# A change to a kernel

A Trainium2 kernel in raw Bass. Each change is traced through the code before it is run; then its result is given, and at the end why.

## The inputs

From the reference program:

~~~python
kernel_name = 'mk_perceiver_d2_seqx_r4_086a09'
~~~

The reference program's inputs, by name, type and shape:

~~~text
x: float32 [4, 256, 256]
ctx_1024: float32 [4, 4096, 256]
_lenS2: int32 [4]
L0_xattn_ln_gamma: float32 [256]
L0_xattn_ln_beta: float32 [256]
L0_xattn_w_q: float32 [256, 1024]
L0_xattn_w_kv: float32 [256, 2048]
L0_xattn_w_out: float32 [1024, 256]
L0_xattn_b_out: float32 [256]
L0_xattn_gate: float32 [1]
L0_attn_w_qkv: float32 [256, 768]
L0_attn_b_qkv: float32 [768]
L0_attn_w_out: float32 [256, 256]
L0_attn_b_out: float32 [256]
L0_ffn_w1s: float32 [256, 1024]
L0_ffn_w2s: float32 [256, 1024]
L0_ffn_w3s: float32 [1024, 256]
L0_ffn_W1: float32 [8, 256, 1024]
L0_ffn_W2: float32 [8, 256, 1024]
L0_ffn_W3: float32 [8, 1024, 256]
L0_ffn_Wg: float32 [256, 8]
L1_xattn_Wq: float32 [256, 256]
L1_xattn_Wk: float32 [256, 256]
L1_xattn_Wv: float32 [256, 256]
L1_xattn_Wo: float32 [256, 256]
L1_attn_W_qkv: float32 [256, 768]
L1_attn_W_proj: float32 [256, 256]
L1_attn_b_proj: float32 [256]
L1_attn_lambda_q1: float32 [8]
L1_attn_lambda_k1: float32 [8]
L1_attn_lambda_q2: float32 [8]
L1_attn_lambda_k2: float32 [8]
L1_attn_subln_w: float32 [16]
L1_ffn_gate_w: float32 [32, 256]
L1_ffn_e_bias: float32 [32]
L1_ffn_up_w: float32 [32, 128, 256]
L1_ffn_down_w: float32 [32, 256, 128]
L1_ffn_shared_up_w: float32 [512, 256]
L1_ffn_shared_down_w: float32 [256, 512]
~~~

## The kernel

This version passes the check below. Parts that the changes do not touch are left out, as marked.

~~~python
from contextlib import ExitStack
import numpy as np
import concourse.bass as bass
from concourse import mybir
F32 = mybir.dt.float32
F32R = mybir.dt.float32r
I32 = mybir.dt.int32
ALU = mybir.AluOpType
ACT = mybir.ActivationFunctionType
AX = mybir.AxisListType
P = 128
B = 4
SQ = 256
SK = 4096
D = 256
KD = D // P
TOK = B * SQ
NT = TOK // P
EPS = 1e-5
class Scope:
# ... lines 21 to 24 left out
    def ps(self, name, shape, dt=F32):
        return self.stack.enter_context(self.nc.psum_tensor(f"{self.prefix}_{name}", shape, dt))
    def sem(self, name, ahead=0):
        handle = self.nc.alloc_semaphore(name=f"{self.prefix}_{name}")
        if self.start + ahead:
            self.nc.gpsimd.sem_inc(handle, self.start + ahead)
        return handle
def normalize_and_transpose(nc, name, x, xT, ident, affine=None, twice=False, rows=None):
    with nc.cleanup_on_exit(), ExitStack() as stack:
# ... lines 34 to 43 left out
        pt = [s.ps(f"pt{i}", [P, 512]) for i in range(2)]
# ... lines 45 to 59 left out
        def _(dve):
            for n in range(norms):
# ... lines 62 to 82 left out
                last = n == norms - 1
                for t in range(NT):
                    dve.tensor_scalar(xn[:, t, :], src[:, t, :], mv[:, t, 0:1], rfin[:, t:t + 1],
                                      ALU.subtract, ALU.mult).then_inc(xn_ready if last and affine is None else normed, 1)
                if last and affine is not None:
# ... lines 88 to 96 left out
        def _(pe):
            for t in range(NT):
# ... lines 99 to 101 left out
                for k in range(KD):
                    ins = pe.transpose(pt[t % 2][:, k * P:(k + 1) * P], xn[:, t, k * P:(k + 1) * P], ident[:, :])
                ins.then_inc(transposed, 1)
        @block.scalar
        def _(act):
# ... lines 107 to 109 left out
            for t in range(NT):
                act.wait_ge(transposed, t + 1)
                act.activation(xT[:, :, t * P:(t + 1) * P], pt[t % 2][:, 0:D].rearrange("p (k n) -> p k n", k=KD),
                               ACT.Copy).then_inc(evacuated, 1)
def project_queries(nc, name, w, xT, inner, scale, q_high, q_low):
    blocks = inner // P
    halves = TOK // 512
    with nc.cleanup_on_exit(), ExitStack() as stack:
# ... lines 118 to 122 left out
        pq = [s.ps(f"pq{i}", [P, 512]) for i in range(2)]
# ... lines 124 to 131 left out
        units = [(m, h) for m in range(blocks) for h in range(halves)]
        @block.sync
        def _(sp):
            sp.dma_start(wq[:, :, :], w.rearrange("(k p) n -> p k n", p=P)).then_inc(w_in, 16)
            for n, (m, h) in enumerate(units):
                rows, cols = slice(m * P, (m + 1) * P), slice(h * 512, (h + 1) * 512)
                sp.wait_ge(high_ready, n + 1)
                sp.dma_start(q_high[rows, cols], high[n % 2][:, :].bitcast(F32)).then_inc(high_out[n % 2], 16)
                sp.wait_ge(low_ready, n + 1)
                sp.dma_start(q_low[rows, cols], low[n % 2][:, :].bitcast(F32)).then_inc(low_out[n % 2], 16)
            for i in range(2):
                sp.wait_ge(high_out[i], 16 * len(units) // 2)
                sp.wait_ge(low_out[i], 16 * len(units) // 2)
        @block.tensor
        def _(pe):
            pe.wait_ge(w_in, 16)
            for n, (m, h) in enumerate(units):
# ... lines 149 to 155 left out
        def _(act):
            for n in range(len(units)):
# ... lines 158 to 160 left out
                act.activation(qs[n % 2][:, :], pq[n % 2][:, :], ACT.Copy, scale=scale).then_inc(q_scaled, 1)
# ... lines 162 to 164 left out
                act.activation(high[n % 2][:, :], qs[n % 2][:, :], ACT.Copy).then_inc(high_ready, 1)
        @block.vector
        def _(dve):
            for n in range(len(units)):
# ... lines 169 to 173 left out
PAIRS = 8
CH = SK // P
CG = SK // 512
UN = CH // 2
RING = 4
def wide_attention(nc, ctxT, w_kv, q_high, q_low, ctx_split, w_split, o_out, ident, ones):
    DH = 64
    G = B * PAIRS
    QUADS = G // 2
    R = 8
    SS = CH // 4
    LAST = SS * G
    BANKS = 4
    SUMS = CH - 1
    BLOCKS = B * CG
    with nc.cleanup_on_exit(), ExitStack() as stack:
# ... lines 190 to 194 left out
        w_k = [s.sb(f"w_k{i}", [P, 2, KD, P], F32R) for i in range(2)]
        w_v = s.sb("w_v", [P, 2, KD, 2 * P], F32R)
        keys_high = [s.sb(f"keys_high{i}", [P, SK], F32R) for i in range(2)]
        keys_low = [s.sb(f"keys_low{i}", [P, SK], F32R) for i in range(2)]
# ... lines 199 to 203 left out
        qh = [s.sb(f"qh{i}", [P, SQ], F32R) for i in range(3)]
        ql = [s.sb(f"ql{i}", [P, SQ], F32R) for i in range(3)]
        m_wide = s.sb("m_wide", [P, 2 * SQ])
        m_neg = s.sb("m_neg", [P, 4, P])
        mx = s.sb("mx", [P, 2, 2, CG])
        mrow = s.sb("mrow", [P, 4])
        o_raw = s.sb("o_raw", [P, 2 * SQ])
        rden = s.sb("rden", [P, SQ])
        o_sb = s.sb("o_sb", [P, SQ])
# ... lines 213 to 220 stand in the diff
        high_ready, low_ready = s.sem("high_ready"), s.sem("low_ready")
        k_ctx_in = [s.sem(f"k_ctx_in{i}") for i in range(2)]
        v_ctx_in = [s.sem(f"v_ctx_in{i}") for i in range(2)]
        wk_in, wv_in, q_in = [s.sem(f"wk_in{i}") for i in range(2)], s.sem("wv_in"), [s.sem(f"q_in{i}") for i in range(3)]
# ... lines 225 to 227 left out
        w_stored = [s.sem(f"w_stored{i}") for i in range(2)]
        opened = s.sem("opened")
        kproj_done, kh_ready, kl_ready = (s.sem(n) for n in ("kproj_done", "kh_ready", "kl_ready"))
        vproj_done, v_ready = s.sem("vproj_done"), s.sem("v_ready")
# ... lines 232 to 255 stand in the diff
        def _(sp):
            def split_of(i):
                return w_split[i * P:(i + 1) * P, :].rearrange("p (a k j n) -> p (a k) j n", a=2, k=KD, j=2)
            def weights_stored(pair):
                n = (pair - 1) % PAIRS
                sp.wait_ge(w_stored[n % 2], 16 * (n // 2 + 1))
            def key_weights(g):
                weights_stored(g % PAIRS)
                if g >= 2:
                    sp.wait_ge(kproj_done, (g - 1) * CG)
                sp.dma_start(w_k[g % 2][:, :, :, :].rearrange("p a k n -> p (a k) n").bitcast(F32), split_of(g % PAIRS)[:, :, 0, :]
                             ).then_inc(wk_in[g % 2], 16)
# ... lines 268 to 274 left out
            def queries(g):
                if g >= 3:
                    sp.wait_ge(s_ready, (g - 2) * CH)
                rows, cols = slice(g % PAIRS * P, (g % PAIRS + 1) * P), slice(g // PAIRS * SQ, (g // PAIRS + 1) * SQ)
                sp.dma_start(qh[g % 3][:, :].bitcast(F32), q_high[rows, cols]).then_inc(q_in[g % 3], 16)
                sp.dma_start(ql[g % 3][:, :].bitcast(F32), q_low[rows, cols]).then_inc(q_in[g % 3], 16)
            def fetch(n):
                if n >= 2:
                    sp.wait_ge(low_ready, n - 1)
                sp.dma_start(land[n % 2][:, :, :], ctxT[n // CG:n // CG + 1, :, n % CG * 512:(n % CG + 1) * 512]
                             .rearrange("o (k p) n -> p (o k) n", p=P)).then_inc(land_in[n % 2], 16)
# ... lines 286 to 293 left out
            def key_context(kb):
                if kb >= CG + 2:
                    sp.wait_ge(kproj_done, kb - 1)
                sp.dma_start(k_ctx[kb % 2][:, :, :, :].rearrange("p a k n -> p (a k n)").bitcast(F32),
                             split_block(kb // (CG * PAIRS) * CG + kb % CG)).then_inc(k_ctx_in[kb % 2], 16)
# ... lines 299 to 303 left out
            def leave(a):
                sp.wait_ge(o_ready, a + 1)
                sp.dma_start(o_out[a * P:(a + 1) * P, :], o_sb[:, :]).then_inc(o_stored, 16)
            fetch(0)
            sp.dma_start(k_land, w_kv[:, 0:P].rearrange("(k p) n -> p k n", p=P)).then_inc(first_in, 16)
            sp.dma_start(v_land, w_kv[:, PAIRS * P:(PAIRS + 2) * P].rearrange("(k p) n -> p k n", p=P)).then_inc(first_in, 16)
            fetch(1)
            queries(0)
            for k in range(CG):
                if k + 2 < CG + 2:
                    fetch(k + 2)
                store(k)
                if k == 3:
                    queries(1)
                    key_weights(1)
                if k == 5:
                    key_context(CG)
                if k == 6:
                    key_context(CG + 1)
            key_weights(2)
            queries(2)
# ... lines 325 to 350 stand in the diff
        def _(pe):
            def open_banks():
                pe.wait_ge(v_ready, 2 * CG)
# ... lines 354 to 360 stand in the diff
                    pe.wait_ge(high_ready, k + 1)
# ... lines 362 to 378 stand in the diff
            def project_values(q, hb, bank):
                vb = CG * q + hb // 2
                if q == 0:
                    source = stage[vb % 2]
                    if hb == 0:
                        pe.wait_ge(first_ready, 2)
                    if hb >= BANKS:
                        pe.wait_ge(v_ready, hb - BANKS + 1)
                else:
                    source = v_ctx[vb % 2]
                    pe.wait_ge(v_ctx_in[vb % 2], 16 * ((vb - CG) // 2 + 1))
                    if hb == 0:
                        pe.wait_ge(wv_in, 32 * q)
                for i in range(2):
                    cols = slice((hb % 2 * 2 + i) * P, (hb % 2 * 2 + i + 1) * P)
                    n = 0
                    for c in range(KD):
                        for part, of in ((0, 0), (1, 0), (0, 1)):
                            ins = pe.matmul(bank[:, i * 256:(i + 1) * 256], source[:, of, c, cols], w_v[:, part, c, :],
# ... lines 398 to 412 stand in the diff
                pe.wait_ge(neg_ready, g + 1)
# ... lines 414 to 427 stand in the diff
                        ins = pe.matmul(ps_o[h * DH:(h + 1) * DH, 0:SQ], values[:, c, col:col + DH],
# ... lines 429 to 434 stand in the diff
                                    start=True, stop=True)
                ins.then_inc(den_done, 1)
            def scores(t):
                a, c = t // (2 * SS), t % (2 * SS) * 2
                if c == 0:
                    pe.wait_ge(kl_ready, CG * (a + 1))
                pe.wait_ge(init_done, 2 * t + 2)
                for i in range(2):
                    cols = slice((c + i) * P, (c + i + 1) * P)
                    for n, (of, q) in enumerate(((keys_low, qh), (keys_high, qh), (keys_high, ql))):
                        for h in range(2):
                            r = slice(h * DH, (h + 1) * DH)
                            ins = pe.matmul(ps_s[(2 * t + h) % BANKS][:, i * SQ:(i + 1) * SQ], of[a % 2][r, cols], q[a % 3][r, :],
# ... lines 448 to 492 stand in the diff
                act.wait_ge(land_in[n % 2], 16 * (n // 2 + 1))
                if n >= 2:
                    act.wait_ge(stored[n % 2], 16 * (n // 2))
                if 2 <= n < CG + 2:
# ... lines 497 to 513 stand in the diff
                act.wait_ge(wide_ready, n // CH + 1)
                if n >= BANKS:
                    act.wait_ge(exp_done, n - BANKS + 1)
                else:
                    act.wait_ge(opened, 1)
                of_head = m_wide[:, n % 2 * SQ:(n % 2 + 1) * SQ].unsqueeze(1).to_broadcast([P, 2, SQ])
                act.activation(ps_s[n % BANKS][:, :].rearrange("p (c n) -> p c n", c=2), of_head, ACT.Copy).then_inc(init_done, 1)
            def exponents(n):
                act.wait_ge(s_ready, n + 1)
                c, h = n // 2 * 2, n % 2
                if c >= R:
                    act.wait_ge(pv_done, (c - R) // 4 + 1)
                    act.wait_ge(summed, sums_through(c + 1 - R))
                act.activation(probs[:, c % R:c % R + 2, h * SQ:(h + 1) * SQ], ps_s[n % BANKS][:, :].rearrange("p (c n) -> p c n", c=2),
                               ACT.Exp).then_inc(exp_done, 1)
# ... lines 529 to 556 stand in the diff
        def _(dve):
            def split_low(n):
                dve.wait_ge(high_ready, n + 1)
                if n >= 2:
# ... lines 561 to 563 left out
            def split_first_weights():
                dve.wait_ge(first_in, 32)
                dve.tensor_copy(w_k[0][:, 0, :, :], k_land).then_inc(first_high, 1)
                dve.tensor_copy(w_v[:, 0, :, :], v_land).then_inc(first_high, 1)
                dve.wait_ge(first_high, 1)
# ... lines 569 to 605 stand in the diff
                if a:
                    dve.wait_ge(o_stored, 16 * a)
                dve.tensor_tensor(o_sb[:, :], o_raw[:, 0:SQ], rden[:, :], ALU.mult).then_inc(o_ready, 1)
            split_low(0)
# ... lines 610 to 647 stand in the diff
                a, c = n // CH, n % CH
                to = acc[a % 2]
                pool.wait_ge(exp_done, n // 2 * 2 + 2)
                if c == 0:
                    return
                if c == 1:
                    if a >= 2:
                        pool.wait_ge(den_done, a - 1)
# ... lines 656 to 685 left out
            for n in range(G * CH):
                add(n)
def project_out(nc, name, oT, inner, w, x, bias=None, gate=None):
    blocks = inner // P
    in_dram = len(oT.shape) == 2
    with nc.cleanup_on_exit(), ExitStack() as stack:
# ... lines 692 to 698 left out
        pp = [s.ps(f"pp{i}", [P, 512]) for i in range(2)]
# ... lines 700 to 753 left out
def narrow_attention(nc, ctx_split, w_k, w_v, lens, q_high, q_low, k_rows, edges, o_out, ident, consts):
# ... lines 755 to 759 left out
    ST = CH // 2
    VW = DH + 1
    H = 2 * PAIRS
    G = B * PAIRS
# ... lines 764 to 767 left out
    HK = SK // 2
    with nc.cleanup_on_exit(), ExitStack() as stack:
# ... lines 770 to 787 left out
        mx = s.sb("mx", [P, 2, 2, CG])
# ... lines 789 to 793 left out
        ps_s = [s.ps(f"ps_s{i}", [P, 512]) for i in range(2)]
        ps_m = [s.ps(f"ps_m{i}", [P, 2, 512]) for i in range(2)]
        ps_p = s.ps("ps_p", [P, 512])
        ps_o = s.ps("ps_o", [P, 2, SQ])
# ... lines 798 to 809 left out
        vp_done, v_ready = s.sem("vp_done"), s.sem("v_ready")
        keys_in = [[s.sem(f"keys_in{i}{half}") for half in range(2)] for i in range(3)]
        q_in = [s.sem(f"q_in{i}") for i in range(3)]
        s_ready, exp_done, pv_done = s.sem("s_ready"), s.sem("exp_done"), s.sem("pv_done")
        m_done, m_taken, m_link, msplit_ready = (s.sem(n) for n in ("m_done", "m_taken", "m_link", "msplit_ready"))
        mT_done, q_ready = s.sem("mT_done"), s.sem("q_ready")
        ov_ready, summed, rden_ready, o_ready = (s.sem(n) for n in ("ov_ready", "summed", "rden_ready", "o_ready"))
        o_stored = [s.sem(f"o_stored{i}") for i in range(2)]
        block = stack.enter_context(nc.Block())
        LEAD = 3
        def units(a, t):
            if t + LEAD >= ST:
                taken = [(a + 2, t + LEAD - ST)]
            elif a == 0 and t < LEAD + 1:
                taken = [(1, u) for u in ((0,), (1, 2), (3, 4), (5, 6))[t]]
            else:
                taken = [(a + 1, t + LEAD)]
            return [unit for unit in taken if unit[0] < G]
# ... lines 828 to 834 left out
        for value, first, last in ((False, 0, N), (True, CG, N)):
            for n in range(first, last):
# ... lines 837 to 840 left out
        def first_bank(n, half):
            return ps_m[1][:, 0, :] if half == 0 and n < 4 else ps_p
        @block.sync
        def _(sp):
# ... lines 845 to 856 left out
            def store_keys(n, m):
                b, k = divmod(n, CG)
                cols = slice(k * 512, (k + 1) * 512)
                rows = 2 * b * D + m * P
                sp.wait_ge(hi_ready, 1 + 2 * n + m + 1)
                sp.dma_start(k_rows[rows:rows + P, cols], k_high[m][:, :].bitcast(F32)).then_inc(hi_stored[m], 16)
                sp.wait_ge(lo_ready, 1 + 2 * n + m + 1)
                sp.dma_start(k_rows[rows + D:rows + D + P, cols], k_masked[m][:, :]).then_inc(lo_stored[m], 16)
            def load_keys(a, half):
                b, i = divmod(a, PAIRS)
                m = i // 4
                cols = slice(half * HK, (half + 1) * HK)
# ... lines 869 to 873 left out
                for h in range(2):
                    r = h * HEAD
                    sp.dma_start(keys[a % 3][r:r + KEYS, cols].bitcast(F32), edges[4 * b:4 * b + 4, cols]
                                 ).then_inc(keys_in[a % 3][half], 16)
                    for t in range(3):
                        rows = (2 * b + t % 2) * D + i * W + h * DH
                        sp.dma_start(keys[a % 3][r + KEYS + t * DH:r + KEYS + (t + 1) * DH, cols].bitcast(F32),
                                     k_rows[rows:rows + DH, cols]).then_inc(keys_in[a % 3][half], 16)
            def load_queries(a):
# ... lines 883 to 885 left out
                for h in range(2):
                    for t, src in enumerate((q_high, q_high, q_low)):
# ... lines 888 to 893 left out
            def store_out(a):
                sp.wait_ge(o_ready, 1 + a + 1)
                sp.dma_start(o_out[a * W:(a + 1) * W, :], o_sb[a % 2][:, :]).then_inc(o_stored[a % 2], 16)
            for j, src in enumerate((w_k, w_v)):
# ... lines 898 to 925 left out
            for a in range(G):
                if a + 2 < G:
# ... lines 928 to 939 left out
            store_out(G - 1)
            for i in range(2):
                sp.wait_ge(o_stored[i], 1 + 16 * (G // 2))
        @block.tensor
        def _(pe):
            def project_keys(n, m, bank, parts=range(KD)):
                i = buffer(n, False)
                if m == 0 and 0 in parts:
                    pe.wait_ge(ctx_in[i], 1 + 16 * loads[False, n])
                for c in parts:
                    for x, (w, of) in enumerate(((w_high, 0), (w_high, 1), (w_low, 0))):
                        ins = pe.matmul(bank[:, :], w[:, 0, c, m * P:(m + 1) * P], ctx[i][:, of, c, :],
                                        start=(c == 0 and x == 0), stop=(c == KD - 1 and x == 2))
                if KD - 1 in parts:
                    ins.then_inc(kp_done, 1)
            def project_values(n, half, bank):
                i = buffer(n, True)
                if half == 0:
                    pe.wait_ge(ctx_in[i], 1 + 16 * loads[True, n])
                for j in range(2):
                    cols = slice((2 * half + j) * P, (2 * half + j + 1) * P)
                    x = 0
                    for c in range(KD):
                        for of, w in ((0, w_high), (0, w_low), (1, w_high)):
                            ins = pe.matmul(bank[:, j * D:(j + 1) * D], ctx[i][:, of, c, cols], w[:, 1, c, :],
                                            start=(x == 0), stop=(x == 3 * KD - 1))
                            x += 1
                ins.then_inc(vp_done, 1)
            def maximum(a, u):
# ... lines 969 to 977 left out
                pe.wait_ge(m_taken, 1 + max(n - 1, 0))
                for h in range(2):
                    r = slice(h * HEAD, h * HEAD + ROWS)
                    ins = pe.matmul(ps_m[n % 2][:, h, :], q[a % 3][r, half * P:(half + 1) * P], keys[a % 3][r, k * 512:(k + 1) * 512],
# ... lines 982 to 1002 left out
            def weigh(a, u):
                b, i = divmod(a, PAIRS)
                pe.wait_ge(exp_done, 1 + a * CH + 4 * u + 4)
                if u == 0:
                    pe.wait_ge(ov_ready, 1 + a)
                    pe.wait_ge(v_ready, 1 + 2 * CG * (b + 1))
# ... lines 1009 to 1014 left out
                ins.then_inc(pv_done, 1)
# ... lines 1016 to 1024 left out
            for n in range(FIRST):
# ... lines 1026 to 1028 left out
                for half in range(2 if n < CG else 0):
                    pe.wait_ge(v_ready, 1 + (2 * n + half if n >= 4 else max(2 * n + half - 1, 0)))
# ... lines 1031 to 1038 left out
            pe.wait_ge(v_ready, 1 + 2 * CG)
            for a in range(G):
                kb, vb = k_block(a), v_block(a)
                old = v_block(a - 1) if a else None
                for t in range(ST):
# ... lines 1044 to 1053 left out
                    if t == 0 and old is not None:
                        pe.wait_ge(v_ready, 1 + 2 * old + 1)
                        project_values(old, 1, ps_p)
                    if t == 4 and a:
                        pe.wait_ge(masked, 1 + 2 * min(a + FIRST, N))
                        pe.wait_ge(v_ready, 1 + 2 * min(a + CG, N))
                        add_up(a - 1)
                    if t in (6, 8) and kb is not None:
                        pe.wait_ge(o_ready, 1 + a)
# ... lines 1063 to 1066 left out
                    if t == 14 and vb is not None:
                        pe.wait_ge(o_ready, 1 + a)
# ... lines 1069 to 1076 left out
        def _(act):
            def take_high(n, m):
                act.wait_ge(masked, 1 + 2 * n + m + 1)
                act.wait_ge(hi_stored[m], 1 + 16 * n)
                act.activation(k_high[m][:, :], k_masked[m][:, :], ACT.Copy).then_inc(hi_ready, 1)
            def take_values(n, half, bank):
                b, k = divmod(n, CG)
                act.wait_ge(vp_done, 1 + 2 * n + half + 1)
                if b >= 2:
                    act.wait_ge(pv_done, 1 + (b - 1) * PAIRS * CG)
                if n == CG and half == 0:
                    act.wait_ge(ones_ready, 1 + 2)
                c = 4 * k + 2 * half
                act.activation(v_all[b % 2][:, c:c + 2, :, 0:DH], bank[:, :].rearrange("p (c h d) -> p c h d", c=2, h=H),
                               ACT.Copy).then_inc(v_ready, 1)
            def exponents(a, t, h):
                c = a * CH + 2 * t
                act.wait_ge(s_ready, 1 + c + h + 1)
                if c >= RP:
                    act.wait_ge(pv_done, 1 + (c - RP) // 4 + 1)
                act.activation(probs[:, c % RP:c % RP + 2, h * SQ:(h + 1) * SQ],
                               ps_s[h][:, :].rearrange("p (c n) -> p c n", c=2), ACT.Exp).then_inc(exp_done, 1)
            def take_maximum(a):
                act.wait_ge(mT_done, 1 + a + 1)
                for h in range(2):
                    act.activation(q[a % 3][h * HEAD:h * HEAD + 2, :], ps_m[1][h * HEAD:h * HEAD + 2, 0, 0:SQ],
                                   ACT.Copy).then_inc(q_ready, 1)
# ... lines 1104 to 1126 left out
        def _(dve):
# ... lines 1128 to 1141 left out
            def take_maximum(a, u):
                k, half = divmod(u, 2)
                n = a * ST + u
                dve.wait_ge(m_done, 1 + n + 1)
                dve.tensor_reduce(mx[:, half, :, k], ps_m[n % 2][:, :, :], AX.X, ALU.max).then_inc(m_taken, 1)
            def finish_maximum(a):
                dve.wait_ge(m_taken, 1 + (a + 1) * ST)
                dve.tensor_reduce(mrow[:, :], mx[:, :, :, :].rearrange("p a h k -> p (a h) k"), AX.X, ALU.max).then_inc(m_link, 1)
                dve.wait_ge(m_link, 1 + 2 * a + 1)
                dve.wait_ge(mT_done, 1 + a)
                dve.tensor_scalar(msplit[:, :, 0], mrow[:, :], -1.0, None, ALU.mult).then_inc(m_link, 1)
                dve.wait_ge(m_link, 1 + 2 * a + 2)
                dve.scalar_tensor_tensor(msplit[:, :, 1], mrow[:, :], -1.0, msplit[:, :, 0].bitcast(F32),
                                         ALU.mult, ALU.subtract).then_inc(msplit_ready, 1)
            def copy_out(a):
                dve.wait_ge(pv_done, 1 + (a + 1) * CG)
                dve.wait_ge(summed, 1 + a)
                dve.tensor_copy(ov[:, :], ps_o[:, a % 2, :]).then_inc(ov_ready, 1)
            def divide(a):
                dve.wait_ge(summed, 1 + a + 1)
                dve.reciprocal(rden[:, :], ps_p[0:W, SQ:2 * SQ]).then_inc(rden_ready, 1)
# ... lines 1163 to 1263 left out
def self_attention(nc, name, xT, w, o_rows, ident, consts, bias=None, v_bias=None, v_rows=None, minus_lam=None):
    DV = 16
# ... lines 1266 to 1274 left out
    with nc.cleanup_on_exit(), ExitStack() as stack:
# ... lines 1276 to 1291 left out
        mx = [s.sb(f"mx{i}", [P, 4, 2]) for i in range(2)]
# ... lines 1293 to 1297 left out
        ps_m = [s.ps(f"ps_m{i}", [P, 2, 512]) for i in range(2)]
        ps_two = [s.ps(f"ps_two{i}", [P, 2, 512]) for i in range(2)]
        ps_s = [ps_two[0][:, i, :] for i in range(2)]
        ps_q, ps_o = ps_two[1][:, 0, :], ps_two[1][:, 1, :]
# ... lines 1302 to 1304 left out
        v_done, v_ready, v_stored = s.sem("v_done"), s.sem("v_ready"), s.sem("v_stored")
# ... lines 1306 to 1308 left out
        m_done, m_taken, m_link, msplit_ready = (s.sem(n) for n in ("m_done", "m_taken", "m_link", "msplit_ready"))
        t_done, q_ready, wide_ready = s.sem("t_done"), s.sem("q_ready"), s.sem("wide_ready")
        s_done, exp_done, w_done, ov_ready = (s.sem(n) for n in ("s_done", "exp_done", "w_done", "ov_ready"))
        a_done, r_link, taken, second_ready, joined = (s.sem(n) for n in ("a_done", "r_link", "taken", "second_ready", "joined"))
# ... lines 1313 to 1338 left out
        def _(sp):
# ... lines 1340 to 1349 left out
            if not diff:
# ... lines 1351 to 1353 left out
                for b in (0, 2, 1, 3):
                    for c in range(2):
                        for j in range(8):
                            col = (8 * c + j) * DV
# ... lines 1358 to 1361 left out
        def _(pe):
            def project_values(t):
                if t >= 2:
                    pe.wait_ge(v_ready, t - 1)
                for k in range(KD):
                    ins = pe.matmul((ps_o if t % 2 else ps_q)[:, 0:D], xT[:, k, t * P:(t + 1) * P], w_sb[:, k, 2 * D:3 * D],
                                    start=(k == 0), stop=(k == KD - 1))
                ins.then_inc(v_done, 1)
# ... lines 1370 to 1378 left out
            def spread_four(e):
# ... lines 1380 to 1383 left out
                for part, of in enumerate((high, low)):
# ... lines 1385 to 1392 left out
                    for n, (src, col) in enumerate(turns):
                        last = part == 1 and n == len(turns) - 1
# ... lines 1395 to 1400 left out
            def maximum(n, u):
                U = 2 * n + u
                if U >= 2:
                    pe.wait_ge(m_taken, U - 1)
                for half in range(2):
                    for x in range(2):
                        tile, rows, _, _ = place(n, 2 * u + x)
                        ins = pe.matmul(ps_m[U % 2][:, x, half * SQ:(half + 1) * SQ], q_all[rows, tile, half * P:(half + 1) * P],
                                        k_all[rows, tile, :], start=True, stop=True, tile_position=(rows.start, 0))
                ins.then_inc(m_done, 1)
# ... lines 1411 to 1511 left out
            def copy_out(n):
                act.wait_ge(w_done, n + 1)
                if n >= 2:
                    act.wait_ge(a_done, n - 1)
                act.activation(ov[n % 2][:, :], ps_o[:, 0:SQ], ACT.Copy).then_inc(ov_ready, 1)
# ... lines 1517 to 1532 left out
            def take_values(t):
                dve.wait_ge(v_done, t + 1)
                bank = (ps_o if t % 2 else ps_q)[:, 0:D]
                if diff:
                    dve.tensor_copy(v_all[:, t // 2, t % 2, :, 0:DV], bank.rearrange("p (h d) -> p h d", d=DV)).then_inc(v_ready, 1)
                else:
                    dve.tensor_tensor(v_row[:, t, :], bank, v_bias_sb[:, :], ALU.add).then_inc(v_ready, 1)
# ... lines 1540 to 1553 left out
            def take_maximum(n, u):
                dve.wait_ge(m_done, 2 * n + u + 1)
                if n >= 2:
                    dve.wait_ge(msplit_ready, n - 1)
                dve.tensor_reduce(mx[n % 2][:, 2 * u:2 * u + 2, :], ps_m[u][:, :, :].rearrange("p x (a n) -> p x a n", a=2), AX.X, ALU.max
                                  ).then_inc(m_taken, 1)
# ... lines 1560 to 1694 left out
def head_rms(nc, rows, weight):
    DV = 16
    DOWN, LIMIT = 2.0 ** -32, 2.0 ** 66
    TOO_BIG = 2.0 ** 128 * DOWN * DOWN
    G = NT * D // DV
# ... lines 1700 to 1837 left out
def gated_experts(nc, xT, xn, w_gate, order, below, w1, w2, w3, w12_rows, w3_rows, x_slots, y_slots, x, ident, ones):
    NE = 8
    BLOCKS = (TOK + NE * (P - 1)) // P
    INTER = w1.shape[1]
    IB = INTER // P
    TH = TOK // 512
    HALF = IB // 2
    WIDE = HALF * P
# ... lines 1846 to 1856 left out
        block_of, earlier = order_sb[:, 16:32], order_sb[:, 32:96].rearrange("p (a b) -> p a b", a=NE)
# ... lines 1858 to 1911 left out
        units = [(ib, th) for ib in range(IB) for th in range(TH)]
# ... lines 1913 to 2217 left out
def squared_experts(nc, xT, up, down, weights, x):
    E = up.shape[0]
    TH = TOK // 512
# ... lines 2221 to 2336 left out
        ident = s.sb("ident", [P, P])
# ... lines 2338 to 2357 left out
        def queries(name, w, inner, scale, high, low, affine=None):
            with ExitStack() as inner_stack:
                xT = Scope(nc, inner_stack, name).sb("xT", [P, KD, TOK])
                normalize_and_transpose(nc, name + "_norm", x, xT, ident, affine, affine is not None)
                project_queries(nc, name + "_proj", w, xT, inner, scale, high, low)
# ... lines 2363 to 2478 left out
~~~

## The check

Each version is built for the chip and then run in the instruction-level simulator with its race detector on. The run must end, and the outputs must be finite and agree with the reference within bounds. A version can fail by a data race, a semaphore race, a deadlock, NaN or inf, wrong values, a read of memory that it has not written, or a refusal by the build. The simulator fills memory that was never written with NaN and refuses most reads of bytes that still belong to an earlier tile.

## Change 1, to the kernel above

~~~diff
--- before.py
+++ after.py
@@ -213,8 +213,7 @@
         v_land = acc[0][:, :].rearrange("p (k n) -> p k n", k=KD)
         k_land = rden[:, :].rearrange("p (k n) -> p k n", k=KD)
         ps_s = [s.ps(f"ps_s{i}", [P, 512]) for i in range(BANKS)]
-        ps_m = s.ps("ps_m", [P, 2, 512])
-        ps_k = s.ps("ps_k", [P, 512])
+        ps_x = [s.ps(f"ps_x{i}", [P, 512]) for i in range(3)]
         ps_o = s.ps("ps_o", [P, 512])
         land_in = [s.sem(f"land_in{i}") for i in range(2)]
         stored = [s.sem(f"stored{i}") for i in range(2)]
@@ -232,24 +231,34 @@
         init_done, s_ready, exp_done, pv_done, summed = (s.sem(n) for n in ("init_done", "s_ready", "exp_done", "pv_done", "summed"))
         m_done, m_taken, m_link, neg_ready = (s.sem(n) for n in ("m_done", "m_taken", "m_link", "neg_ready"))
         mT_done, wide_ready = s.sem("mT_done"), s.sem("wide_ready")
-        den_done, o_copied, rden_ready, o_ready = (s.sem(n) for n in ("den_done", "o_copied", "rden_ready", "o_ready"))
+        den_done, num_copied, den_copied, rden_ready, o_ready = (
+            s.sem(n) for n in ("den_done", "num_copied", "den_copied", "rden_ready", "o_ready"))
         o_stored = s.sem("o_stored")
         block = stack.enter_context(nc.Block())
-        def key_block(j):
-            n = CG + j + 2
-            return n if CG <= n < G * CG else None
+        def key_blocks(j):
+            return [] if j % 2 else [n for n in (CG + j + 2, CG + j + 3) if n < G * CG]
+        def keys_before(j):
+            return min(G * CG, CG + (j + 3) // 2 * 2)
         def max_block(j):
             n = j + 1
             return (1 + n // SS, n % SS) if 0 <= n < SS * (G - 1) else None
-        def maxima_through(j):
-            return 2 * (CG + min(max(j + 2, 0), SS * (G - 1)))
+        def maxima_before(j):
+            return 4 * (CG + min(max(j + 1, 0), SS * (G - 1)))
         def value_units(j):
             q, f = (j + 6) // (2 * SS), (j + 6) % (2 * SS)
-            if not 1 <= q < QUADS or f > 13:
+            if f % 2 or not 1 <= q < QUADS:
                 return []
-            return [(q, hb) for hb in ((f,) if f < 12 else (2 * f - 12, 2 * f - 11))]
+            first = (0, 2, 5, 7, 9, 11, 14, 16, 16)
+            return [(q, hb) for hb in range(first[f // 2], first[f // 2 + 1])]
         def values_before(j):
             return 2 * CG + sum(len(value_units(i)) for i in range(-2, j))
+        def turning(j):
+            return j % SS == SS - 2 and j // SS + 1 < G
+        def unit_banks(j):
+            return (1, 2) if turning(j) else (0, 1, 2)
+        def maximum_banks(j, half):
+            last = 1 if j % 2 and len(value_units(j - 1)) == 2 and not turning(j - 1) else 2
+            return (0, 3 - last) if half == 0 else (last, 0)
         def sums_through(c):
             return c // CH * SUMS + max(c % CH, 1)
         @block.sync
@@ -325,26 +334,27 @@
             value_weights(1)
             for j in range(-2, LAST):
                 a, st = j // SS, j % SS
-                if j >= 0 and st == 3 and a < BLOCKS - CG:
+                if j >= 0 and st == 0 and a >= 2:
+                    leave(a - 2)
+                if j >= 0 and st == 1 and 3 <= a + 2 < G:
+                    queries(a + 2)
+                if j >= 0 and st == 2 and a < BLOCKS - CG:
                     store(a + CG)
-                kb = key_block(j - 1)
-                if kb is not None and kb + 2 < G * CG:
-                    key_context(kb + 2)
-                for q, hb in value_units(j - 1):
+                if j >= 0 and st == 3 and a + CG + 2 < BLOCKS:
+                    fetch(a + CG + 2)
+                if j >= 0 and st == 6 and a + 3 < G:
+                    key_weights(a + 3)
+                for kb in key_blocks(j):
+                    if kb + 2 < G * CG:
+                        key_context(kb + 2)
+                for q, hb in value_units(j):
                     if hb % 2 and CG * q + hb // 2 + 2 < QUADS * CG:
                         value_context(CG * q + hb // 2 + 2)
                 if j in (2, 4):
                     value_context(CG + j // 2 - 1)
-                if j >= 0 and st == 1 and 3 <= a + 2 < G:
-                    queries(a + 2)
-                if j >= 0 and st == 4 and a + CG + 2 < BLOCKS:
-                    fetch(a + CG + 2)
-                if j >= 0 and st == 4 and a:
-                    leave(a - 1)
-                if j >= 0 and st == 6 and a + 3 < G:
-                    key_weights(a + 3)
                 if j >= 2 * SS and j % (2 * SS) == SS and j // (2 * SS) + 1 < QUADS:
                     value_weights(j // (2 * SS) + 1)
+            leave(G - 2)
             leave(G - 1)
             sp.wait_ge(o_stored, 16 * G)
         @block.tensor
@@ -354,7 +364,7 @@
                 for i in range(BANKS):
                     ins = pe.matmul(ps_s[i][:, :], keys_high[0][:, 0:P], keys_high[0][:, 0:512], start=True, stop=True)
                 ins.then_inc(opened, 1)
-            def project_keys(kb):
+            def project_keys(kb, bank):
                 g, k = kb // CG, kb % CG
                 if g == 0:
                     source = stage[k % 2]
@@ -362,17 +372,17 @@
                     pe.wait_ge(low_ready, k + 1)
                     if k == 0:
                         pe.wait_ge(first_ready, 1)
+                    else:
+                        pe.wait_ge(kl_ready, k)
                 else:
                     source = k_ctx[kb % 2]
                     pe.wait_ge(k_ctx_in[kb % 2], 16 * ((kb - CG) // 2 + 1))
                     if k == 0:
                         pe.wait_ge(wk_in[g % 2], 16 * ((g + 1) // 2))
-                if kb:
-                    pe.wait_ge(kl_ready, kb)
                 n = 0
                 for c in range(KD):
                     for part, of in ((0, 0), (0, 1), (1, 0)):
-                        ins = pe.matmul(ps_k[:, :], w_k[g % 2][:, part, c, :], source[:, of, c, :],
+                        ins = pe.matmul(bank[:, :], w_k[g % 2][:, part, c, :], source[:, of, c, :],
                                         start=(n == 0), stop=(n == 3 * KD - 1))
                         n += 1
                 ins.then_inc(kproj_done, 1)
@@ -398,15 +408,13 @@
                                             start=(n == 0), stop=(n == 3 * KD - 1))
                             n += 1
                 ins.then_inc(vproj_done, 1)
-            def maximum(g, k, half):
+            def maximum(g, k, half, banks):
                 if k == 0 and half == 0:
                     pe.wait_ge(q_in[g % 3], 32 * (g // 3 + 1))
                 pe.wait_ge(kh_ready, g * CG + k + 1)
-                if g or k or half:
-                    pe.wait_ge(m_taken, (g * CG + k) * 2 + half)
                 for h in range(2):
                     r = slice(h * DH, (h + 1) * DH)
-                    ins = pe.matmul(ps_m[:, h, :], qh[g % 3][r, half * P:(half + 1) * P],
+                    ins = pe.matmul(ps_x[banks[h]][:, :], qh[g % 3][r, half * P:(half + 1) * P],
                                     keys_high[g % 2][r, k * 512:(k + 1) * 512], start=True, stop=True)
                 ins.then_inc(m_done, 1)
             def turn_maximum(g):
@@ -414,14 +422,14 @@
                 for h in range(2):
                     for half in range(2):
                         col = h * SQ + half * P
-                        ins = pe.matmul(ps_m[:, 1, col:col + P], m_neg[:, 2 * half + h, :], ident[:, :], start=True, stop=True)
+                        ins = pe.matmul(ps_x[0][:, col:col + P], m_neg[:, 2 * half + h, :], ident[:, :], start=True, stop=True)
                 ins.then_inc(mT_done, 1)
             def weigh(j):
                 a, st = j // SS, j % SS
                 pe.wait_ge(exp_done, 4 * j + 4)
                 pe.wait_ge(v_ready, 2 * CG * (a // 2) + 2 * st + 2)
-                if st == 0 and a:
-                    pe.wait_ge(o_copied, a)
+                if st == 2 and a:
+                    pe.wait_ge(den_copied, a)
                 for c in range(4 * st, 4 * st + 4):
                     for h in range(2):
                         col = a % 2 * P + h * DH
@@ -429,6 +437,7 @@
                                         probs[:, c % R, h * SQ:(h + 1) * SQ], start=(c == 0), stop=(c == CH - 1))
                 ins.then_inc(pv_done, 1)
             def denominator(a):
+                pe.wait_ge(num_copied, a + 1)
                 pe.wait_ge(summed, (a + 1) * SUMS)
                 for h in range(2):
                     ins = pe.matmul(ps_o[h * DH:(h + 1) * DH, SQ:2 * SQ], ones[:, 0:DH], acc[a % 2][:, h * SQ:(h + 1) * SQ],
@@ -448,45 +457,57 @@
                                             start=False, stop=(n == 2), skip_group_check=True)
                             if i and n == 2:
                                 ins.then_inc(s_ready, 1)
+            def first_maximum(k, half):
+                if k or half:
+                    pe.wait_ge(m_taken, 4 * k + 2 * half)
+                maximum(0, k, half, (0, 1))
             for k in range(CG):
-                project_keys(k)
+                project_keys(k, ps_x[2])
                 project_values(0, 2 * k, ps_s[2 * k % BANKS])
                 if k:
-                    maximum(0, k - 1, 0)
+                    first_maximum(k - 1, 0)
                 project_values(0, 2 * k + 1, ps_s[(2 * k + 1) % BANKS])
                 if k:
-                    maximum(0, k - 1, 1)
-            maximum(0, CG - 1, 0)
-            maximum(0, CG - 1, 1)
+                    first_maximum(k - 1, 1)
+            first_maximum(CG - 1, 0)
+            first_maximum(CG - 1, 1)
             open_banks()
-            for j in range(-2, LAST + 1):
+            for j in range(-2, LAST + 2):
                 a, st = j // SS, j % SS
-                of_max, kb, units = max_block(j), key_block(j), value_units(j)
+                of_max, kbs, units = max_block(j), key_blocks(j), value_units(j)
+                taken = maxima_before(j)
+                reduced = [taken + n if of_max is not None else taken for n in range(5)]
                 if of_max is not None:
-                    pe.wait_ge(v_ready, values_before(j))
-                    if st == 0:
-                        pe.wait_ge(wide_ready, a + 1)
-                    maximum(*of_max, 0)
+                    pe.wait_ge(m_taken, taken)
+                    pe.wait_ge(kl_ready, keys_before(j) - (1 if key_blocks(j - 1) and not value_units(j - 1) else 0))
+                    pe.wait_ge(v_ready, values_before(j) - (1 if value_units(j - 1) else 0))
+                    if turning(j - 1):
+                        pe.wait_ge(wide_ready, a + 2)
+                    maximum(*of_max, 0, maximum_banks(j, 0))
                 if 0 <= j < LAST:
                     scores(2 * j)
                     scores(2 * j + 1)
                 if of_max is not None:
-                    maximum(*of_max, 1)
-                if kb is not None:
-                    project_keys(kb)
-                if st == SS - 1 and a + 1 < G:
-                    pe.wait_ge(m_taken, maxima_through(j))
+                    pe.wait_ge(m_taken, reduced[1])
+                    pe.wait_ge(kl_ready, keys_before(j))
+                    pe.wait_ge(v_ready, values_before(j))
+                    maximum(*of_max, 1, maximum_banks(j, 1))
+                for i, kb in enumerate(kbs):
+                    pe.wait_ge(m_taken, reduced[2 + i])
+                    project_keys(kb, ps_x[1 + i])
+                if turning(j):
+                    pe.wait_ge(m_taken, reduced[4])
                     turn_maximum(a + 1)
-                for n, (q, hb) in enumerate(units):
-                    pe.wait_ge(m_taken, maxima_through(j))
-                    pe.wait_ge(v_ready, values_before(j))
-                    if n and st == SS - 1 and a + 1 < G:
-                        pe.wait_ge(wide_ready, a + 2)
-                    project_values(q, hb, ps_m[:, n, :])
-                if j >= 1:
+                for (q, hb), b in zip(units, unit_banks(j)):
+                    pe.wait_ge(m_taken, reduced[4])
+                    if b:
+                        pe.wait_ge(kl_ready, min(keys_before(j) + b, G * CG))
+                    project_values(q, hb, ps_x[b])
+                if j % 2 and st == 1 and j > 1:
+                    denominator(a - 1)
+                if j % 2 and 0 < j < LAST:
                     weigh(j - 1)
-                if st == 0 and j > 0:
-                    denominator(a - 1)
+                    weigh(j)
         @block.scalar
         def _(act):
             def split(n):
@@ -497,17 +518,17 @@
                     act.wait_ge(kproj_done, n - 1)
                     act.wait_ge(vproj_done, 2 * (n - 1))
                 act.activation(stage[n % 2][:, 0, :, :], land[n % 2][:, :, :], ACT.Copy).then_inc(high_ready, 1)
-            def take_keys(kb):
+            def take_keys(kb, bank):
                 g, k = kb // CG, kb % CG
                 act.wait_ge(kproj_done, kb + 1)
                 if g >= 2:
                     act.wait_ge(s_ready, (g - 2) * CH + 4 * k + 4)
-                act.activation(keys_high[g % 2][:, k * 512:(k + 1) * 512], ps_k[:, :], ACT.Copy).then_inc(kh_ready, 1)
+                act.activation(keys_high[g % 2][:, k * 512:(k + 1) * 512], bank[:, :], ACT.Copy).then_inc(kh_ready, 1)
             def take_maximum(g):
                 act.wait_ge(mT_done, g + 1)
                 if g:
                     act.wait_ge(init_done, g * CH)
-                act.activation(m_wide[:, :], ps_m[:, 1, :], ACT.Copy).then_inc(wide_ready, 1)
+                act.activation(m_wide[:, :], ps_x[0][:, :], ACT.Copy).then_inc(wide_ready, 1)
             def initial(n):
                 if n >= LAST * 4:
                     return
@@ -529,28 +550,30 @@
             split(0)
             split(1)
             for k in range(CG):
-                take_keys(k)
+                take_keys(k, ps_x[2])
                 if k + 2 < CG:
                     split(k + 2)
             for i in range(2):
                 act.wait_ge(w_stored[i], 16 * (PAIRS // 2))
             for j in range(-2, LAST):
                 a, st = j // SS, j % SS
-                turning = st == SS - 1 and a + 1 < G
-                kb = key_block(j)
+                kbs = key_blocks(j)
                 if j >= 0:
                     for n in range(4):
                         exponents(4 * j + n)
-                if j >= -1 and not turning:
+                if j >= -1:
                     initial(4 * j + 4)
-                if kb is not None:
-                    take_keys(kb)
-                if turning:
+                if kbs:
+                    take_keys(kbs[0], ps_x[1])
+                if j >= -1:
+                    initial(4 * j + 5)
+                    initial(4 * j + 6)
+                if kbs:
+                    take_keys(kbs[1], ps_x[2])
+                if j >= -1:
+                    initial(4 * j + 7)
+                if turning(j):
                     take_maximum(a + 1)
-                    initial(4 * j + 4)
-                if j >= -1:
-                    for n in range(1, 4):
-                        initial(4 * j + 4 + n)
                 if j >= 0 and st == 1 and a < BLOCKS - CG:
                     split(a + CG)
         @block.vector
@@ -569,37 +592,39 @@
                 dve.tensor_tensor(w_k[0][:, 1, :, :], k_land, w_k[0][:, 0, :, :].bitcast(F32), ALU.subtract).then_inc(first_ready, 1)
                 dve.wait_ge(first_high, 2)
                 dve.tensor_tensor(w_v[:, 1, :, :], v_land, w_v[:, 0, :, :].bitcast(F32), ALU.subtract).then_inc(first_ready, 1)
-            def take_keys(kb):
+            def take_keys(kb, bank):
                 g, k = kb // CG, kb % CG
                 cols = slice(k * 512, (k + 1) * 512)
                 dve.wait_ge(kh_ready, kb + 1)
-                dve.tensor_tensor(keys_low[g % 2][:, cols], ps_k[:, :], keys_high[g % 2][:, cols].bitcast(F32),
+                dve.tensor_tensor(keys_low[g % 2][:, cols], bank[:, :], keys_high[g % 2][:, cols].bitcast(F32),
                                   ALU.subtract).then_inc(kl_ready, 1)
             def take_values(q, hb, bank):
                 dve.wait_ge(vproj_done, 2 * CG * q + hb + 1)
                 if q:
                     dve.wait_ge(pv_done, (2 * q - 1) * SS + hb // 2 + 1)
                 dve.tensor_copy(values[:, 2 * hb:2 * hb + 2, :], bank.rearrange("p (c n) -> p c n", c=2)).then_inc(v_ready, 1)
-            def take_maximum(g, k, half):
+            def take_maximum(g, k, half, banks):
                 dve.wait_ge(m_done, (g * CG + k) * 2 + half + 1)
-                dve.tensor_reduce(mx[:, half, :, k], ps_m[:, :, :], AX.X, ALU.max).then_inc(m_taken, 1)
+                for h in range(2):
+                    dve.tensor_reduce(mx[:, half, h, k:k + 1], ps_x[banks[h]][:, :], AX.X, ALU.max).then_inc(m_taken, 1)
             def finish_maximum(g):
-                dve.wait_ge(m_taken, (g + 1) * 2 * CG)
+                dve.wait_ge(m_taken, (g + 1) * 4 * CG)
                 dve.tensor_reduce(mrow[:, :], mx[:, :, :, :].rearrange("p a h k -> p (a h) k"), AX.X, ALU.max).then_inc(m_link, 1)
                 dve.wait_ge(m_link, g + 1)
                 if g:
                     dve.wait_ge(mT_done, g)
                 dve.tensor_scalar(m_neg[:, :, :], mrow[:, :].unsqueeze(2).to_broadcast([P, 4, P]), -1.0, None, ALU.mult
                                   ).then_inc(neg_ready, 1)
-            def copy_out(a):
-                dve.wait_ge(den_done, a + 1)
+            def copy_numerator(a):
+                dve.wait_ge(pv_done, (a + 1) * SS)
                 if a:
                     dve.wait_ge(o_ready, a)
-                dve.tensor_copy(o_raw[:, :], ps_o[:, :]).then_inc(o_copied, 1)
+                dve.tensor_copy(o_raw[:, 0:SQ], ps_o[:, 0:SQ]).then_inc(num_copied, 1)
+            def copy_denominator(a):
+                dve.wait_ge(den_done, a + 1)
+                dve.tensor_copy(o_raw[:, SQ:2 * SQ], ps_o[:, SQ:2 * SQ]).then_inc(den_copied, 1)
             def invert(a):
-                dve.wait_ge(o_copied, a + 1)
-                if a:
-                    dve.wait_ge(o_ready, a)
+                dve.wait_ge(den_copied, a + 1)
                 dve.reciprocal(rden[:, :], o_raw[:, SQ:2 * SQ]).then_inc(rden_ready, 1)
             def multiply(a):
                 dve.wait_ge(rden_ready, a + 1)
@@ -610,38 +635,41 @@
             split_first_weights()
             split_low(1)
             for k in range(CG):
-                take_keys(k)
+                take_keys(k, ps_x[2])
                 take_values(0, 2 * k, ps_s[2 * k % BANKS][:, :])
                 if k:
-                    take_maximum(0, k - 1, 0)
+                    take_maximum(0, k - 1, 0, (0, 1))
                 take_values(0, 2 * k + 1, ps_s[(2 * k + 1) % BANKS][:, :])
                 if k:
-                    take_maximum(0, k - 1, 1)
+                    take_maximum(0, k - 1, 1, (0, 1))
                 if k + 2 < CG:
                     split_low(k + 2)
-            take_maximum(0, CG - 1, 0)
-            take_maximum(0, CG - 1, 1)
-            for j in range(-2, LAST + 3):
+            take_maximum(0, CG - 1, 0, (0, 1))
+            take_maximum(0, CG - 1, 1, (0, 1))
+            for j in range(-2, LAST + SS):
                 a, st = j // SS, j % SS
-                of_max, kb = max_block(j), key_block(j)
+                of_max, kbs = max_block(j), key_blocks(j)
                 if of_max is not None:
-                    take_maximum(*of_max, 0)
-                if st == 1 and j > 1:
-                    copy_out(a - 1)
+                    take_maximum(*of_max, 0, maximum_banks(j, 0))
+                    take_maximum(*of_max, 1, maximum_banks(j, 1))
+                if st == 0 and j > 0:
+                    copy_numerator(a - 1)
                 if st == 2 and j > 2:
-                    multiply(a - 1)
-                if of_max is not None:
-                    take_maximum(*of_max, 1)
+                    copy_denominator(a - 1)
+                if turning(j):
+                    finish_maximum(a + 1)
+                if kbs:
+                    take_keys(kbs[0], ps_x[1])
                 if j >= 0 and st == 2 and a < BLOCKS - CG:
                     split_low(a + CG)
-                if kb is not None:
-                    take_keys(kb)
-                for n, (q, hb) in enumerate(value_units(j)):
-                    take_values(q, hb, ps_m[:, n, :])
-                if st == 1 and j > 1:
+                if kbs:
+                    take_keys(kbs[1], ps_x[2])
+                for (q, hb), b in zip(value_units(j), unit_banks(j)):
+                    take_values(q, hb, ps_x[b][:, :])
+                if st == 5 and j > 5:
                     invert(a - 1)
-                if st == SS - 2 and a + 1 < G:
-                    finish_maximum(a + 1)
+                if st == 7 and j > 7:
+                    multiply(a - 1)
         @block.gpsimd
         def _(pool):
             def add(n):
~~~

### Trace

1. Constants: CH=32, CG=8, SS=8, G=32, LAST=256, R=8. Hunks in order:
- PSUM: `ps_m` (2 banks) and `ps_k` become `ps_x[0..2]`.
- Semaphores: `o_copied` splits into `num_copied` and `den_copied`. New schedule helpers; keys and values move in groups on even j.
- SP loop: `leave`, `store`, `fetch` and the context loads move; `leave(G - 2)` is added.
- PE `project_keys`, `maximum`: bank arguments; `turn_maximum` writes `ps_x[0]`; waits on `kl_ready` (for g≥1) and `m_taken` move to the callers.
- PE `weigh` waits `den_copied` at st 2; `denominator` waits `num_copied`.
- PE loop: runs to 257; `denominator` at st 1; two `weigh` calls per odd j.
- ACT: bank arguments, `take_maximum` at st 6.
- DVE: one reduce per head (4 `m_taken` per block); `copy_out` splits in two; loop runs to 263.

2. Space and operands. PSUM holds 4+3+1 = 8 banks, all there are. The new reduce takes [128,512] of PSUM into `mx[:, half, h, k:k + 1]`, [128,1]. `take_keys` on DVE has one PSUM input. No GpSimd or DMA operand is in PSUM.

3. Counts. `max_block(j)` exists for j=-1..246, and `maxima_before(-1)`=32, which equals the prologue's 8×4. `key_blocks(-2)`=[8,9], `key_blocks(244)`=[254,255], empty from 246, so `kbs[1]` always exists. Units per f=0..14 are 2,3,2,2,2,3,2,0, sum 16. Turning steps that have units have f=4 or 12 with 2 units, matching `unit_banks`=(1,2), so `zip` drops none.

4. `ps_x` on even j. Half 0 writes banks (0,1), half 1 writes (2,0), so `m_taken` frees banks 0,1,2,0 at taken+1..4. Half 1 waits `reduced[1]`, keys into bank 1 wait `reduced[2]`, into bank 2 `reduced[3]`, and the turn or unit into bank 0 waits `reduced[4]`. At j=12 keys are 22,23 and `keys_before`=22; a unit into bank 1 waits `kl_ready` 23, into bank 2 waits 24. `kl_ready` follows `kh_ready`, so ACT's read is covered as well.

5. `ps_x` on odd j, four cases of j-1.
- Two units (banks 0,1): last=1, half 0 writes (0,2) after full `kl_ready` and `v_ready`-1; half 1 waits the full count.
- Three units: half 0 writes (0,1) after `v_ready`-1.
- Turning: bank 0 is freed by `wide_ready, a + 2`; at j=-1 that is 1, given by `take_maximum(0)` at j=-2.
- No units: `kl_ready`-1 frees bank 1, and the full count precedes bank 2.
Each bank has its wait.

6. Removed wait `kl_ready, kb` for g≥1. At j=-2 `project_keys(9, ps_x[2])` overwrites the bank that DVE's `take_keys(7)` read. It waits `m_taken` 32, raised by a DVE reduce six instructions later. The Trainium skill, "PSUM — Partial Sum Buffer", says that VectorE's queue is strict FIFO and that an increment attached to an engine instruction fires on its completion, so the read is over by then.

7. Maximum turn. At j=8a+6 `finish_maximum(a+1)` waits `m_taken` 32(a+2) = `reduced[4]`. ACT has issued `initial` up to 4j+7 = 32a+31, so `init_done` reaches (a+1)·32 as awaited. `initial(32a+32)` at the next step needs `wide_ready` a+2, already raised.

8. Paired `weigh`. `exponents` of step j waits `pv_done` j-1, meaning weigh(j-2), which PE issues at j-1 or j-2. `take_values(q, hb)` needs weigh(16q-8+hb//2): at j=16q-4, hb=4 needs weigh(16q-6), issued at 16q-5. weigh at 16q+5 needs 12 units and has 14; at 16q+7 it needs 16, finished at 16q+6. No cycle forms.

9. SP. `leave(a-2)` at j=8a waits `o_ready` a-1, from `multiply(a-2)` at j=8a-1. `multiply(30)` at j=255 needs `o_stored` 480, from `leave(29)` at 248; `multiply(31)` at 263 needs `leave(30)`, issued after the loop. At j=58 `store(15)` precedes `key_context(71)` of the same block; `store` and `split_block` are left out, so the wait between them is not decided here. `store(a + CG)` has its producer `split_low` at the same j, after `take_keys(kbs[0])`, whose context was issued at j-2.

10. `o_raw` and `rden`. `invert` lost its `o_ready` wait, but `copy_numerator(a)` keeps `dve.wait_ge(o_ready, a)` earlier on DVE, covering `multiply(a-1)` and, through `rden_ready`, `invert(a-1)`. `multiply` sees the numerator through `num_copied` → `den_done` → `den_copied` → `rden_ready`.

11. `ps_o` is one bank: numerator in columns 0:256, denominator in 256:512. At st 1 PE issues `denominator(a-1)` after `num_copied` a, then at once `weigh(j-1)` and `weigh(j)`, which wait only on `exp_done` and `v_ready`. `start=True` of weigh clears bits and leaves the denominator data. On PE, `den_copied` is awaited only by the st 2 weigh. Can `copy_denominator(a-1)`, which itself waits only `den_done`, read the bank while those two weighs write it?

12. Middle trip, j=10. DVE first runs `take_maximum(*of_max, …)`, waiting `m_done` from PE's `maximum` of step 10, issued after weigh(8) and weigh(9). The Trainium skill, "TensorE: Matmul & The Clock Gate", states that matmuls start and end in program order, so both weighs are finished. This holds for j=10,18,…,242.

13. Trip j=250, a=31. `max_block(250)` is None, since 251 ≥ 248. DVE's program there: j=247 `multiply(29)`; j=248 `copy_numerator(30)` after `pv_done` 248, which covers weigh(247) only; `key_blocks(248)` is empty and `value_units(248)` has f=14, empty; j=249 nothing; j=250 `copy_denominator(30)` after `den_done` 31. PE at j=249 raises `den_done` to 31 and goes on to weigh(248) and weigh(249), writing `ps_o[…, 0:SQ]` on partitions 0–127. Nothing orders these 16 matmuls with DVE's read of `ps_o[:, SQ:2 * SQ]`. The Trainium skill, "PSUM — Partial Sum Buffer", says a TensorE write and a VectorE read in the same bank and quadrant collide even on disjoint columns. `exp_done` 996 is probably met already, as weigh(248) lags a step, so both engines start on the same event. The passing code closed this with `o_copied` before the st 0 weigh.

14. Last trip. `denominator(31)` at j=257 has no weigh after it (`j < LAST` fails), so `copy_denominator(31)` at 258 has the bank alone.

15. Weighing. Build, bank rotation and wait counts close; the DRAM order of step 9 rests on unprinted lines. The one fault the printed lines show is the unordered PE write and DVE read of the `ps_o` bank for group 30, missing an edge on every schedule. The bytes are disjoint, so a pass remains possible if only byte overlaps are flagged. The forecast is a PSUM bank conflict near the end of `wide_attention`.

Verdict before the run: it fails with a data race (chance of passing: 20 in 100).

### Result

The version failed with a data race.

~~~text
PsumBankConflict: PSUM bank conflict (core 0): DVE READ(wa_ps_o) and the earlier PE WRITE(wa_ps_o) both use PSUM bank 7, partitions 0-31, and nothing orders them: the earlier instruction is PE instruction #13865 and engine DVE is only synchronized with PE instructions through #13858.
Prior Instruction I-20474 :  PE Matmult out=[dt.float32@wa_ps_o_set:[[512, 64], [1, 256]]] in=[dt.float32@wa_probs_set+1536:[[4096, 128], [1, 256]], dt.float32@wa_values_set+896:[[8192, 128], [1, 64]]] start_tensor_calc=False stop_tensor_calc=False tile_size=(128, 64) tile_position=(0, 0) 
Current Instruction I-32184 : DVE TensorCopy wait:S[wa_den_done]>=31 out=[dt.float32@wa_o_raw_set+256:[[512, 128], [1, 256]]] in=[dt.float32@wa_ps_o_set+256:[[512, 128], [1, 256]]]  update:S[wa_den_copied]++1
~~~

## Trying a fix

Step 13: `copy_denominator(30)` waits `den_done` 31, PE #13858; #13865 is `weigh(248)`, chunk 3, head 0. A `den_copied` wait before that pair would deadlock middle trips, so the copy must wait until `pv_done` counts both weighs, capped at `LAST`. No printed twin.

~~~diff
--- before.py
+++ after.py
@@ -623,4 +623,5 @@
             def copy_denominator(a):
                 dve.wait_ge(den_done, a + 1)
+                dve.wait_ge(pv_done, min((a + 1) * SS + 2, LAST))
                 dve.tensor_copy(o_raw[:, SQ:2 * SQ], ps_o[:, SQ:2 * SQ]).then_inc(den_copied, 1)
             def invert(a):
~~~

For group 30 the copy now waits `pv_done` 250, raised by `weigh(249)`, while `weigh(250)` still waits `den_copied` 31, so the bank is idle. Earlier groups already had this order through `m_done`. Group 31 needs only 256, reached before `denominator(31)`. PE issues both weighs at step 249 without needing this copy, so no cycle forms. The remaining risk is a later fault that the stop hid, in the short tail or in unprinted lines. Chance of passing: 86 in 100.

The patched version passed the check.

The pass confirms that the new wait orders the pair; the patched version was not run on a chip. It cures the fault. Groups 0 to 29 already had this order through `m_done`, and for group 31 the cap makes a wait of 256 that `num_copied` already covers. What is given up is group 30's copy beside the two weighs, which was the fault itself. The try's "must wait" is too strong: a `den_copied` wait of 31 on PE ahead of weigh(248) alone would order the pair too, because at j=250 DVE waits for no `maximum` (not run).

## Why change 1 failed

Rule: two engines must not use one PSUM bank and 32-partition quadrant unordered, even on disjoint columns. It comes from the PSUM page cited in step 13. Before the change, `pe.wait_ge(o_copied, a)` ahead of the st 0 weigh kept the next group's matmuls out of the bank until DVE had copied both halves.

By that page, an overlap on a chip would raise `PSUM_COLLISION` and likely corrupt the denominators read (not run).

The trace in hindsight. Steps 12 and 13 decided it, and both hold.

Step 6 is false in "six instructions later": after `take_keys(7)` come two `take_values` copies and eight reduces, so the reduce raising `m_taken` to 32 is the tenth.

Step 15's doubt, "only byte overlaps are flagged", is settled: the check goes by bank and partitions. Step 9 rested on the left-out `store` and `split_block`. The patched version keeps those lines and the step 6 order unchanged, which clears them for the simulator only. Step 13's timing from `exp_done` 996 was a guess, and the finding does not need it.

To carry over. When a loop is rescheduled and a PSUM read is ordered only through a wait belonging to another conditional step, trace the last trips, where that step drops out. Check each bank shared by two results for a wait before and a wait after the read.
